# A change to a kernel

A Trainium2 kernel in raw Bass. Each change is traced through the code before it is run; then its result is given, and at the end why.

## The inputs

From the reference program:

~~~python
kernel_name = 'mk_cond_seq_d1_seqx_r2_4a9d24'
_drawn_inputs = setup_inputs
def setup_inputs(seed: int=0):
    np.random.seed(seed)
    _w = jnp.asarray
    def _rec_inputs():
        import jax
        import jax.numpy as jnp
        _rk = jax.random.key(seed)
        x = 7.22e-05 + 1 * jax.random.normal(jax.random.fold_in(_rk, 1), (2, 2048, 512), jnp.float32)
        _lenS = 2048 - jax.random.randint(jax.random.fold_in(_rk, 7), (2,), 0, max(1, 2048 // 4) + 1, jnp.int32)
        _lenS2 = 2048 - jax.random.randint(jax.random.fold_in(_rk, 8), (2,), 0, max(1, 2048 // 4) + 1, jnp.int32)
        cond_1024 = 0.0061147 + 1.02565 * jax.random.normal(jax.random.fold_in(_rk, 11), (2, 512), jnp.float32)
        return (x, cond_1024)
    x, cond_1024 = _rec_inputs()
    def _L0_cond_setup():
        import jax, jax.numpy as jnp
        import numpy as np
        B, L, D, NH, MLP = (4, 1024, 512, 16, 2048)
        KD = D // NH
        EPS = 1e-05
        def layer_norm(x, scale=None):
            mu = jnp.mean(x, axis=-1, keepdims=True)
            var = jnp.var(x, axis=-1, keepdims=True)
            y = (x - mu) * jax.lax.rsqrt(var + EPS)
            return y * scale if scale is not None else y
        def rotary_pos_emb(x):
            dim, seq = (x.shape[-1], x.shape[-2])
            inv_freqs = 10000.0 ** (-jnp.arange(0, dim, 2, dtype=jnp.float32) / dim)
            grid = jnp.arange(seq, dtype=jnp.float32)[:, None] * inv_freqs[None, :]
            sin = jnp.repeat(jnp.sin(grid), 2, axis=-1)
            cos = jnp.repeat(jnp.cos(grid), 2, axis=-1)
            x1, x2 = (x[..., ::2], x[..., 1::2])
            xs = jnp.stack([-x2, x1], axis=-1).reshape(x.shape)
            return x * cos + xs * sin
        key = jax.random.key(seed)
        ks = jax.random.split(key, 11)
        def lin(k, fan_in, fan_out):
            return jax.random.normal(k, (fan_in, fan_out), jnp.float32) / np.sqrt(fan_in)
        return {'x': jax.random.normal(ks[0], (B, L, D), jnp.float32), 't_emb': jax.random.normal(ks[1], (B, 1, D), jnp.float32), 'w_scale': lin(ks[2], D, D), 'w_offset': lin(ks[3], D, D), 'wq': lin(ks[4], D, D), 'wk': lin(ks[5], D, D), 'wv': lin(ks[6], D, D), 'wo': lin(ks[7], D, D), 'mlp_ln_scale': jnp.ones((D,), jnp.float32), 'w1': lin(ks[8], D, MLP), 'w2': lin(ks[9], MLP, D)}
    _L0_cond_all = _L0_cond_setup()
    _L0_cond_in = {k: v for k, v in _L0_cond_all.items() if k in ('w_scale', 'w_offset', 'wq', 'wk', 'wv', 'wo', 'mlp_ln_scale', 'w1', 'w2')}
    del _L0_cond_all
    return {'x': x, 'cond_1024': cond_1024, 'L0_cond_w_scale': _L0_cond_in['w_scale'], 'L0_cond_w_offset': _L0_cond_in['w_offset'], 'L0_cond_wq': _L0_cond_in['wq'], 'L0_cond_wk': _L0_cond_in['wk'], 'L0_cond_wv': _L0_cond_in['wv'], 'L0_cond_wo': _L0_cond_in['wo'], 'L0_cond_mlp_ln_scale': _L0_cond_in['mlp_ln_scale'], 'L0_cond_w1': _L0_cond_in['w1'], 'L0_cond_w2': _L0_cond_in['w2']}
def setup_inputs(seed=0):
    import zlib
    import numpy as np
    out = dict(_drawn_inputs(seed))
    spreads = {'L0_cond_mlp_ln_scale': (1.0, 0.2)}
    factors = {'L0_cond_w_scale': 2.711, 'L0_cond_wq': 4.07, 'L0_cond_wk': 4.092}
    for name, (base, spread) in spreads.items():
        noise = np.random.default_rng([zlib.crc32(name.encode()), seed]).standard_normal(out[name].shape)
        drawn = base * np.exp(spread * noise) if base else spread * noise
        out[name] = jnp.asarray(drawn.astype(out[name].dtype))
    for name, factor in factors.items():
        out[name] = (out[name] * factor).astype(out[name].dtype)
    return out
~~~

## The kernel

This version passes the check below. Parts that the changes do not touch are left out, as marked.

~~~python
from contextlib import ExitStack
import numpy as np
import concourse.bass as bass
from concourse import mybir
F32 = mybir.dt.float32
F32R = mybir.dt.float32r
ALU = mybir.AluOpType
ACT = mybir.ActivationFunctionType
AX = mybir.AxisListType
P = 128
BATCH, SEQ, D, HEADS, MLP = 2, 2048, 512, 16, 2048
KD = D // HEADS
EPS = 1e-5
T = BATCH * SEQ
CH = 512
NCHUNK = T // CH
TT = CH // P
CT = D // P
FT = MLP // P
G = P // KD
JT = SEQ // P
IC = SEQ // CH
NATT = BATCH * CT * IC
# ... lines 24 to 30 left out
def qkv_stage(nc, x, cond, w_scale, w_offset, wq, wk, wv, cos, sin, ident, qk_d, v_d):
    ctx = ExitStack()
    with ctx:
        def sb(name, shape, dt=F32):
            return ctx.enter_context(nc.sbuf_tensor("a_" + name, shape, dt))
        def sem(name):
            return ctx.enter_context(nc.semaphore("a_" + name))
# ... lines 38 to 40 left out
        TILES = 2 * CT
        BANKS = TILES + TT
        PR = 4
# ... lines 44 to 58 left out
        id_t = sb("id_t", [P, P])
# ... lines 60 to 65 left out
        proj = ctx.enter_context(nc.psum_tensor("a_proj", [P, PR, CH], F32))
        turned = ctx.enter_context(nc.psum_tensor("a_turned", [P, CT, CH], F32))
# ... lines 68 to 94 left out
        with nc.Block() as block:
            @block.sync
            def _(sp):
                for s in (*rot_stored, *v_stored):
                    sp.sem_inc(s, 16)
                sp.dma_start(cond_t[:], cond).then_inc(consts_in, 16)
                sp.dma_start(id_t[:], ident).then_inc(consts_in, 16)
# ... lines 102 to 117 left out
                def chunk(c, par, i, last):
                    if not last:
# ... lines 120 to 126 left out
                    for a in range(TT):
                        sp.wait_ge(proj_out, BANKS * c + TILES + a + 1 + PR)
# ... lines 129 to 135 left out
            def _(act):
                act.sem_inc(proj_out, PR)
                act.wait_ge(mod_mm, 2)
                act.activation(mod[:].rearrange("p w k b -> p (w k b)"), turned[:, 0, 0:2 * CT * BATCH], ACT.Copy).then_inc(mod_done, 1)
# ... lines 140 to 143 left out
                def modulate(c, b):
                    for k in range(CT):
                        act.wait_ge(turned_done, CT * c + k + 1)
                        act.wait_ge(h_split, CT * c + k + 1)
                        act.activation(h_full[:, k % 2], turned[:, k], ACT.Identity, bias=mod[:, 1, k, bass.ds(b, 1)],
                                       scale=mod[:, 0, k, bass.ds(b, 1)]).then_inc(h_full_done, 1)
                def split_w(n):
                    act.wait_ge(w_in_loaded[n % 2], 16 * (n // 2 + 1))
                    for k in range(CT):
                        act.activation(w[:, n - 2, HI, k], w_in[:, n % 2, k], ACT.Copy).then_inc(w_hi, 1)
# ... lines 154 to 157 left out
                def chunk(c, par, i, last):
                    if not last:
                        norm_std(c + 1)
                    for m in range(TILES):
                        act.wait_ge(proj_done, BANKS * c + m + 1)
                        act.wait_ge(swapped, TILES * c + m + 1)
                        act.wait_ge(cos_done, TILES * c + m + 1)
                        act.activation(raw[:, m % RR], proj[:, m % PR], ACT.Copy,
# ... lines 166 to 169 left out
                    if not last:
                        modulate(c + 1, (i + par) // 2)
                    for a in range(TT):
                        act.wait_ge(proj_done, BANKS * c + TILES + a + 1)
                        act.wait_ge(v_stored[a % 2], 16 * (TT // 2 * c + a // 2) + 16)
                        act.activation(v_out[:, a % 2], proj[:, (TILES + a) % PR], ACT.Copy).then_inc(proj_out, 1)
                def high(c, m):
# ... lines 177 to 179 left out
                    act.activation(rot_s[:, s, HI], rot[:, m % RR], ACT.Copy).then_inc(rot_hi, 1)
                chunks_in_pairs(act, NCHUNK // 2, chunk)
            @block.vector
            def _(dve):
                dve.sem_inc(xn_done, TT + 1)
                dve.sem_inc(rot_done, RR)
                dve.sem_inc(h_split, 2)
                dve.sem_inc(swapped, RR)
# ... lines 188 to 217 left out
                def chunk(c, par, i, last):
                    if not last:
                        norm(c + 1, 1 - par)
                    at = (c % IC) * CH
                    for m in range(TILES):
                        k = TILES * c + m
                        s = m % RR
                        dve.wait_ge(proj_out, BANKS * c + m + 1 + PR)
                        dve.wait_ge(rot_done, k + 1)
                        dve.nop(nofuse=True)
                        nc.vector.stream_shuffle(swap[:, s], raw[:, s], [lane ^ 1 for lane in range(KD)]).then_inc(swapped, 1)
                        dve.wait_ge(swapped, k + 1 + RR)
                        nc.vector.tensor_tensor(swap[:, s], swap[:, s], sin_t[:, bass.ds(at, CH)], ALU.mult).then_inc(sin_done, 1)
                        dve.wait_ge(sin_done, k + 1)
                        dve.wait_ge(cos_done, k + 1 + RR)
                        dve.wait_ge(rot_lo, k + 1)
                        nc.vector.tensor_tensor(rot[:, s], swap[:, s], by_cos[:, s], ALU.add).then_inc(rot_done, 1)
                    if not last:
                        split_h(c + 1, 1 - par)
                chunks_in_pairs(dve, NCHUNK // 2, chunk)
            @block.gpsimd
            def _(pool):
                pool.sem_inc(cos_done, RR)
                pool.sem_inc(rot_lo, RR)
                pool.wait_ge(consts_in, 64)
                def low(c, m):
                    pool.wait_ge(rot_hi, TILES * c + m + 1)
                    s = m % SR
                    nc.gpsimd.tensor_tensor(rot_s[:, s, LO], rot[:, m % RR], rot_s[:, s, HI].bitcast(F32),
                                            ALU.subtract).then_inc(rot_lo, 1)
                def chunk(c, par, i, last):
                    at = (c % IC) * CH
                    for m in range(TILES):
                        pool.wait_ge(proj_out, BANKS * c + m + 1 + PR)
                        pool.wait_ge(rot_done, TILES * c + m + 1)
                        pool.nop(nofuse=True)
                        nc.gpsimd.tensor_tensor(by_cos[:, m % RR], raw[:, m % RR], cos_t[:, bass.ds(at, CH)],
                                                ALU.mult).then_inc(cos_done, 1)
                        if m:
                            low(c, m - 1)
                    low(c, TILES - 1)
                chunks_in_pairs(pool, NCHUNK // 2, chunk)
            @block.tensor
            def _(pe):
                pe.wait_ge(consts_in, 64)
                for n in range(2):
                    pe.wait_ge(w_in_loaded[n], 16)
                    for k in range(CT):
                        at = (n * CT + k) * BATCH
                        for kk in range(CT):
                            mm = pe.matmul(turned[:, 0, at:at + BATCH], w_in[:, n, kk, k * P:(k + 1) * P],
                                           cond_t[:, kk, :], start=kk == 0, stop=kk == CT - 1)
                    mm.then_inc(mod_mm, 1)
                def turn(c):
                    pe.wait_ge(xn_done, (TT + 1) * (c + 2))
                    for k in range(CT):
                        for a in range(TT):
                            mm = pe.transpose(turned[:, k, a * P:(a + 1) * P], xn[:, a, k * P:(k + 1) * P], id_t[:])
                        mm.then_inc(turned_done, 1)
                pe.wait_ge(mod_done, 1)
                turn(0)
                def chunk(c, par, i, last):
                    pe.wait_ge(h_split, CT * (c + 1) + 2)
                    for m in range(TILES):
                        wi = m // CT
                        pe.wait_ge(w_lo, CT * (wi + 1))
                        pe.wait_ge(proj_out, BANKS * c + m + 1)
                        cols = bass.ds((m % CT) * P, P)
                        for k in range(CT):
                            for n, (x1, x2) in enumerate(((HI, HI), (HI, LO), (LO, HI))):
                                mm = pe.matmul(proj[:, m % PR], w[:, wi, x1, k, cols], h[:, par, x2, k],
                                               start=k == 0 and n == 0, stop=k == CT - 1 and n == 2)
                        mm.then_inc(proj_done, 1)
                    if not last:
                        turn(c + 1)
                    pe.wait_ge(w_lo, 3 * CT)
                    for a in range(TT):
                        pe.wait_ge(proj_out, BANKS * c + TILES + a + 1)
                        rows = bass.ds(a * P, P)
                        for k in range(CT):
                            for n, (x1, x2) in enumerate(((HI, HI), (HI, LO), (LO, HI))):
                                mm = pe.matmul(proj[:, (TILES + a) % PR], h[:, par, x1, k, rows], w[:, 2, x2, k],
                                               start=k == 0 and n == 0, stop=k == CT - 1 and n == 2)
                        mm.then_inc(proj_done, 1)
                chunks_in_pairs(pe, NCHUNK // 2, chunk)
def attention_stage(nc, qk_d, v_d, ident, y_d):
    ctx = ExitStack()
    with ctx:
        def sb(name, shape, dt=F32):
            return ctx.enter_context(nc.sbuf_tensor("b_" + name, shape, dt))
        def sem(name):
            return ctx.enter_context(nc.semaphore("b_" + name))
        ROWS = 3 * KD
        UNITS = G * TT
        AHEAD = 4
# ... lines 313 to 324 stand in the diff
        q_max = sb("q_max", [ROWS, G, CH], F32R)
        q_main = sb("q_main", [ROWS + 2, 2, G, CH], F32R)
        v_t = sb("v_t", [P, JT, P])
        weight = sb("weight", [P, ER, G, CH])
        sum_pool = sb("sum_pool", [P, 2, G, CH])
        sum_dve = sb("sum_dve", [P, G, CH])
        ones = sb("ones", [P, KD])
        id_t = sb("id_t", [P, P])
        half_max = sb("half_max", [P, UNITS, 2])
        top = sb("top", [P, UNITS])
        top_s = sb("top_s", [P, 2, UNITS], F32R)
        top_row = sb("top_row", [UNITS, 2, P])
        y_raw = sb("y_raw", [P, CH])
        sum_turned = sb("sum_turned", [P, CH // KD, KD])
# ... lines 339 to 348 stand in the diff
        q_max_in = [sem(f"q_max_in{g}") for g in range(G)]
        k_max_in = [sem(f"k_max_in{g}") for g in range(G)]
        kv_in = [sem(f"kv_in{j}") for j in range(IC)]
        top_in = [sem(f"top_in{i}") for i in range(2)]
        main_done = sem("main_done")
        exp_done = sem("exp_done")
        wide_done = sem("wide_done")
        wide_read = sem("wide_read")
        top_done = sem("top_done")
# ... lines 358 to 364 stand in the diff
        y_stored = [sem(f"y_stored{i}") for i in range(2)]
        def slot(n, s, g):
            last = isinstance(n, int) and n == NATT - 1
# ... lines 368 to 373 stand in the diff
            return left > (1 if s + AHEAD >= UNITS else 0)
        def chunks(eng, chunk):
            chunk(0, 0, 0, NATT - 1)
            chunk(1, 1, 0, NATT - 2)
            with eng.Fori(1, NATT // 2 - 1) as i:
                chunk(2 * i, 0, i, NATT)
                chunk(2 * i + 1, 1, i, NATT)
            chunk(NATT - 2, 0, NATT // 2 - 1, 1)
            chunk(NATT - 1, 1, NATT // 2 - 1, 0)
        def stack(name, n):
            for r, part in enumerate((HI, HI, LO) if name == "q" else (HI, LO, HI)):
                src = qk_d[0 if name == "q" else 1][n][part]
                yield slice(r * KD, (r + 1) * KD), src.rearrange("(g d) t -> d g t", d=KD)
        with nc.Block() as block:
            @block.sync
            def _(sp):
                for s in y_stored:
                    sp.sem_inc(s, 16)
                sp.dma_start(id_t[:], ident).then_inc(id_in, 16)
                def load_q_max(n, g):
                    for rows, src in stack("q", n):
                        sp.dma_start(q_max[rows, g].bitcast(F32), src[:, g]).then_inc(q_max_in[g], 16)
                def load_k_max(quad, g):
                    for r, part in enumerate((HI, LO, HI)):
                        src = qk_d[1][bass.ds(IC * quad, IC), part, g * KD:(g + 1) * KD, :].rearrange("j d t -> d j t")
                        sp.dma_start(k_max[r * KD:(r + 1) * KD, g].bitcast(F32).rearrange("d (j t) -> d j t", t=CH),
                                     src).then_inc(k_max_in[g], 16)
                def load_q_main(n, par):
                    for rows, src in stack("q", n):
                        sp.dma_start(q_main[rows, par].bitcast(F32), src).then_inc(q_main_in[par], 16)
                def load_kv(quad, j):
                    for rows, src in stack("k", IC * quad + j):
                        sp.dma_start(k_main[rows, :, j * CH:(j + 1) * CH].bitcast(F32), src).then_inc(kv_in[j], 16)
                    src = v_d[bass.ds((quad // CT) * JT + TT * j, TT), :, bass.ds((quad % CT) * P, P)]
                    sp.dma_start(v_t[:, TT * j:TT * (j + 1)], src.rearrange("j p d -> p j d")).then_inc(kv_in[j], 16)
                def load_top(par):
                    for part in (HI, LO):
                        row = q_main[ROWS + part:ROWS + part + 1, par].bitcast(F32)
                        sp.dma_start(row.rearrange("o g (i t) -> o (g i) t", t=P), top_row[:, part]).then_inc(top_in[par], 16)
                def store_y(quad, ic, par):
                    sp.dma_start(y_d[(quad // CT) * (IC * CT) + ic * CT + quad % CT], y_out[:, par]).then_inc(y_stored[par], 16)
                for g in range(G):
                    load_k_max(0, g)
                    load_q_max(0, g)
                for j in range(IC):
                    load_kv(0, j)
                load_q_main(0, 0)
# ... lines 421 to 427 stand in the diff
                    quad = n // IC
                    if left:
                        sp.wait_ge(main_done, 2 + SLOTS * n)
# ... lines 431 to 437 stand in the diff
                        if g == 1 and not (isinstance(n, int) and n == 0):
                            sp.wait_ge(y_done, n + 1)
                            store_y(quad if ic else quad - 1, (ic - 1) % IC, 1 - par)
                        if g and left and ic == IC - 1:
# ... lines 442 to 448 stand in the diff
                            load_kv(quad + 1, IC - 1)
                for ic in range(IC):
                    chunk(ic, ic, NATT)
                with sp.Fori(1, NATT // IC - 1) as quad:
                    for ic in range(IC):
                        chunk(IC * quad + ic, ic, NATT)
                for ic in range(IC):
                    chunk(NATT - IC + ic, ic, IC - 1 - ic)
                sp.wait_ge(y_done, NATT + 1)
                store_y(NATT // IC - 1, IC - 1, 1)
                for s in y_stored:
# ... lines 460 to 477 stand in the diff
                        old, when = (s - ER) % JT, n - (s < ER)
                        if old in POOL_TILES:
# ... lines 480 to 494 stand in the diff
            def _(dve):
                dve.sem_inc(wide_read, 2)
# ... lines 497 to 550 stand in the diff
                pool.sem_inc(pool_sum, POOL_ADDS)
                pool.sem_inc(y_done, 1)
# ... lines 553 to 567 stand in the diff
                        nc.gpsimd.tensor_tensor(sum_pool[:, par], first, weight[:, t % ER], ALU.add).then_inc(pool_sum, 1)
                chunks(pool, chunk)
                finish(NATT - 1, 1, NATT // 2 - 1)
# ... lines 571 to 660 stand in the diff
        def sb(name, shape, dt=F32):
            return ctx.enter_context(nc.sbuf_tensor("c_" + name, shape, dt))
        def sem(name):
            return ctx.enter_context(nc.semaphore("c_" + name))
        SPLIT_AT = {2: 0, 4: 1, 6: 2, 8: 3}
        WO_AT = {4: 0, 6: 1, 8: 2, 10: 3}
        ADD_AT = {5: 0, 7: 1, 9: 2, 11: 3}
        NORM_AT = 12
        PIECES = CT + CT * CT + FT
        GROUP = CT + FT // CT
        wo_s = sb("wo_s", [P, 2, CT, D], F32R)
        w1_s = sb("w1_s", [P, 2, CT, MLP], F32R)
        w2_s = sb("w2_s", [P, 2, FT, D], F32R)
        scale = sb("scale", [P, CT])
        id_t = sb("id_t", [P, P])
        eps = sb("eps", [P, 1])
        x1 = sb("x1", [P, 2, TT, D])
        xn = sb("xn", [P, TT, D])
        y_s = sb("y_s", [P, 2, 2, CT, P], F32R)
        stats = sb("stats", [P, TT, 6])
        mv = sb("mv", [P, TT, 2])
        std = sb("std", [P, TT])
        rstd = sb("rstd", [P, TT])
        h = sb("h", [P, 2, CT, CH], F32R)
        act_f = sb("act_f", [P, 2, CH])
        act_s = sb("act_s", [P, 2, 2, CH], F32R)
        up_ps = ctx.enter_context(nc.psum_tensor("c_up_ps", [P, 2, CH], F32))
        aux_ps = ctx.enter_context(nc.psum_tensor("c_aux_ps", [P, 2, CH], F32))
        out_ps = ctx.enter_context(nc.psum_tensor("c_out_ps", [P, TT, D], F32))
        consts_in = sem("consts_in")
        eps_set = sem("eps_set")
        piece_in = [sem(f"piece_in{i}") for i in range(TT)]
        piece_hi = sem("piece_hi")
        piece_lo = sem("piece_lo")
        x_in = [sem(f"x_in{i}") for i in range(2)]
        y_in = [sem(f"y_in{i}") for i in range(TT)]
        y_hi = sem("y_hi")
        y_split = sem("y_split")
        wo_done = sem("wo_done")
        x1_done = sem("x1_done")
        stats_in = sem("stats_in")
        stats_done = sem("stats_done")
        std_done = sem("std_done")
        xn_done = sem("xn_done")
        turned = sem("turned")
        h_hi = sem("h_hi")
        h_split = sem("h_split")
        up_done = sem("up_done")
        gelu_done = sem("gelu_done")
        act_hi = sem("act_hi")
        act_split = sem("act_split")
        down_done = sem("down_done")
        out_done = sem("out_done")
        stored = [sem(f"stored{i}") for i in range(2)]
        x_v = x.rearrange("b (c a p) d -> (b c) p a d", a=TT, p=P)
        out_v = out.rearrange("b (c a p) d -> (b c) p a d", a=TT, p=P)
        y_v = y_d.rearrange("(c q) p t -> c p q t", q=CT)
        pieces = [(wo[k * P:(k + 1) * P, :], wo_s[:, HI, k], wo_s[:, LO, k]) for k in range(CT)]
        for j in range(CT):
            cols = slice(j * D, (j + 1) * D)
            pieces += [(w1[k * P:(k + 1) * P, cols], w1_s[:, HI, k, cols], w1_s[:, LO, k, cols]) for k in range(CT)]
            for f in range(FT // CT * j, FT // CT * (j + 1)):
                pieces.append((w2[f * P:(f + 1) * P, :], w2_s[:, HI, f], w2_s[:, LO, f]))
        def group(j):
            return range(CT + GROUP * j, CT + GROUP * (j + 1))
        def chunks(eng, chunk):
            chunk(0, 0)
            with eng.Fori(0, NCHUNK // 2 - 1) as i:
                chunk(2 * i + 1, 1)
                chunk(2 * i + 2, 0)
            chunk(NCHUNK - 1, 1)
        def is_last(c):
            return isinstance(c, int) and c == NCHUNK - 1
        def is_first(c):
            return isinstance(c, int) and c == 0
        with nc.Block() as block:
            @block.sync
            def _(sp):
                for s in stored:
                    sp.sem_inc(s, 16)
                sp.dma_start(id_t[:], ident).then_inc(consts_in, 16)
# ... lines 742 to 759 left out
                def chunk(c, par):
                    if not is_first(c):
                        store(c - 1, 1 - par)
                    if not is_last(c):
                        sp.wait_ge(turned, CT * (c + 1))
# ... lines 765 to 776 left out
            def _(act):
                act.sem_inc(gelu_done, 2)
                act.wait_ge(consts_in, 32)
                act.wait_ge(eps_set, 1)
                def piece_high(k):
                    act.wait_ge(piece_in[k % TT], 16 * (k // TT + 1))
                    act.activation(pieces[k][1], x1[:, 1, k % TT], ACT.Copy).then_inc(piece_hi, 1)
# ... lines 784 to 786 left out
                def h_high(c):
                    for k in range(CT):
                        act.wait_ge(turned, CT * c + k + 1)
                        act.activation(h[:, HI, k], aux_ps[:, k % 2], ACT.Copy, scale=scale[:, k:k + 1]).then_inc(h_hi, 1)
# ... lines 791 to 796 left out
                def chunk(c, par):
                    for f in range(FT):
# ... lines 799 to 804 left out
                        act.activation(act_s[:, f % 2, HI], act_f[:, f % 2], ACT.Copy).then_inc(act_hi, 1)
# ... lines 806 to 814 left out
            def _(dve):
                dve.sem_inc(h_split, 2)
                dve.sem_inc(act_split, 2)
                dve.sem_inc(out_done, TT)
# ... lines 819 to 887 left out
            def _(pe):
                pe.sem_inc(wo_done, 2)
                pe.sem_inc(down_done, 2)
                pe.wait_ge(consts_in, 32)
                TERMS = ((HI, HI), (HI, LO), (LO, HI))
                def project(c, a):
# ... lines 894 to 896 left out
                    for k in range(CT):
                        for n, (s1, s2) in enumerate(TERMS):
                            mm = pe.matmul(aux_ps[:, a % 2], y_s[:, a % 2, s1, k], wo_s[:, s2, k],
                                           start=k == 0 and n == 0, stop=k == CT - 1 and n == 2)
                    mm.then_inc(wo_done, 1)
                def turn(c, k):
                    if k == 0:
                        pe.wait_ge(xn_done, (TT + 1) * (c + 1))
                    if k >= 2:
                        pe.wait_ge(h_split, CT * c + k + 1)
                    for a in range(TT):
                        mm = pe.transpose(aux_ps[:, k % 2, a * P:(a + 1) * P], xn[:, a, k * P:(k + 1) * P], id_t[:])
                    mm.then_inc(turned, 1)
                def up(c, f):
# ... lines 911 to 915 left out
                    for k in range(CT):
                        for n, (s1, s2) in enumerate(TERMS):
                            mm = pe.matmul(up_ps[:, f % 2], w1_s[:, s1, k, f * P:(f + 1) * P], h[:, s2, k],
                                           start=k == 0 and n == 0, stop=k == CT - 1 and n == 2)
                    mm.then_inc(up_done, 1)
                def down(c, f):
# ... lines 922 to 924 left out
                    for a in range(TT):
                        for n, (s1, s2) in enumerate(TERMS):
                            mm = pe.matmul(out_ps[:, a], act_s[:, f % 2, s1, a * P:(a + 1) * P], w2_s[:, s2, f],
                                           start=f == 0 and n == 0, stop=f == FT - 1 and n == 2)
                    mm.then_inc(down_done, 1)
# ... lines 930 to 932 left out
                for k in range(CT):
                    turn(0, k)
                def chunk(c, par):
                    more = not is_last(c)
                    for f in range(FT):
# ... lines 938 to 940 left out
                        if f == FT - 1 and more:
                            turn(c + 1, 0)
                            turn(c + 1, 1)
                        if f:
                            down(c, f - 1)
                    if more:
                        turn(c + 1, 2)
                        turn(c + 1, 3)
                    down(c, FT - 1)
                chunks(pe, chunk)
def tables():
    inv = np.float32(10000.0) ** (-np.arange(0, KD, 2, dtype=np.float32) / np.float32(KD))
    grid = np.repeat(inv.astype(np.float32), 2)[:, None] * np.arange(SEQ, dtype=np.float32)[None, :]
    sign = np.tile(np.array([-1.0, 1.0], np.float32), KD // 2)[:, None]
    return np.tile(np.cos(grid), (G, 1)), np.tile(np.sin(grid) * sign, (G, 1)), np.eye(P, dtype=np.float32)
def layer_kernel(nc, x, cond, w_scale, w_offset, wq, wk, wv, wo, ln_scale, w1, w2, cos, sin, ident, out):
    qk_d = nc.dram_tensor("qk_scratch", (2, NATT, 2, P, CH), F32, kind="Internal").ap()
    v_d = nc.dram_tensor("v_scratch", (T // P, P, D), F32, kind="Internal").ap()
    y_d = nc.dram_tensor("y_scratch", (NATT, P, CH), F32, kind="Internal").ap()
# ... lines 960 to 983 left out
~~~

## The check

Each version is built for the chip and then run in the instruction-level simulator with its race detector on. The run must end, and the outputs must be finite and agree with the reference within bounds. A version can fail by a data race, a semaphore race, a deadlock, NaN or inf, wrong values, a read of memory that it has not written, or a refusal by the build. The simulator fills memory that was never written with NaN and refuses most reads of bytes that still belong to an earlier tile. The race detector takes semaphore waits and drains, with what follows from them, as order. Queue order serves between TensorE's matmuls and transposes, except in the row-tile case below; on another engine it does not order a compute instruction's write after an earlier compute instruction's read, whatever the distance. It also counts as data races, when nothing orders them, two engines on one PSUM bank and 32-partition quadrant, reads included; two matmuls from different row tiles of one tiling mode into one bank and quadrant; and two Pool instructions in which different Q7 cores both read or both write the same 16 partitions, the cores being counted from each operand's start partition. A wait on an engine's compute instruction covers its earlier compute instructions. Most reads of SBUF or PSUM bytes last written under another tensor's name are refused, padding included.

## Change 1, to the kernel above

~~~diff
--- before.py
+++ after.py
@@ -313,12 +313,14 @@
         ER = 8
         TURN_AT = 13
         OUT_AT = 2
-        POOL_TILES = (0, 1, 3, 5, 6, 8, 9, 11, 13, 14)
-        DVE_TILES = (2, 4, 7, 10)
+        POOL_TILES = (0, 1, 3, 5, 6, 8, 9, 10, 12, 13)
+        DVE_TILES = (2, 4, 7, 11)
         PE_TILES = tuple(t for t in range(JT) if t not in POOL_TILES + DVE_TILES)
         POOL_ADDS = len(POOL_TILES) - 1
         DVE_ADDS = G * (len(DVE_TILES) - 1)
+        BANKS = 3
         SLOTS = G * JT + 2
+        WIDE_SLOTS = 2 * UNITS + 1
         HALF = SEQ // 2
         k_main = sb("k_main", [ROWS + 2, G, SEQ], F32R)
         k_max = sb("k_max", [ROWS, G, SEQ], F32R)
@@ -339,10 +341,9 @@
         inverse_c = sb("inverse_c", [P, CH // KD])
         inverse = sb("inverse", [P, CH])
         y_out = sb("y_out", [P, 2, CH])
-        logits = ctx.enter_context(nc.psum_tensor("b_logits", [P, 2, CH], F32))
+        logits = ctx.enter_context(nc.psum_tensor("b_logits", [P, BANKS, CH], F32))
         wide = ctx.enter_context(nc.psum_tensor("b_wide", [P, 2, HALF], F32))
         y_ps = ctx.enter_context(nc.psum_tensor("b_y_ps", [P, CH], F32))
-        sum_ps = ctx.enter_context(nc.psum_tensor("b_sum_ps", [P, CH], F32))
         id_in = sem("id_in")
         consts = sem("consts")
         q_main_in = [sem(f"q_main_in{i}") for i in range(2)]
@@ -358,7 +359,6 @@
         y_steps = sem("y_steps")
         pool_sum = sem("pool_sum")
         dve_sum = sem("dve_sum")
-        sum_done = sem("sum_done")
         y_copied = sem("y_copied")
         inv_steps = sem("inv_steps")
         y_done = sem("y_done")
@@ -368,6 +368,20 @@
             return 2 + SLOTS * n + G * s + g + (2 if s > TURN_AT and not last else 0)
         def turn_slot(n, part):
             return 2 + SLOTS * n + G * (TURN_AT + 1) + part
+        def bank(n, s, g):
+            return slot(n if isinstance(n, int) else 0, s, g) % BANKS
+        def wide_slot(n, s, half):
+            before = 2 * (UNITS + AHEAD) - 1 + WIDE_SLOTS * n
+            with_sums = s > OUT_AT or (s == OUT_AT and half) or (isinstance(n, int) and n == 0)
+            return before + 2 * s + half + (1 if with_sums else 0)
+        def sums_slot(n):
+            if isinstance(n, int) and n >= NATT - 2:
+                return wide_slot(NATT - 2, UNITS - AHEAD - 1, 1) + 1 + n - (NATT - 2)
+            return wide_slot(n + 1, OUT_AT, 1) - 1
+        def pair_of(n, par, s, half):
+            return wide_slot(n if isinstance(n, int) else 2 + par, s, half) % 2
+        def sums_pair(n, par):
+            return sums_slot((n if isinstance(n, int) else 2 + par) - 1) % 2
         def adds_of(tiles, t):
             return max(tiles.index(t), 1)
         def has_unit(s, left):
@@ -421,7 +435,7 @@
                 for g in range(G):
                     sp.wait_ge(wide_done, 2 * TT * (g + 1))
                     load_q_max(1, g)
-                sp.wait_ge(exp_done, 4)
+                sp.wait_ge(exp_done, 2 + BANKS)
                 load_top(0)
                 def chunk(n, ic, left):
                     par = ic % 2
@@ -431,7 +445,8 @@
                         load_q_main(n + 1, 1 - par)
                     for g in range(G):
                         if left > 1:
-                            sp.wait_ge(wide_done, 2 * (UNITS * (n + 1) + TT * (g + 1)))
+                            last_unit = TT * (g + 1) - 1
+                            sp.wait_ge(wide_done, wide_slot(n, last_unit - AHEAD, 1) + 1 if g else wide_slot(n, 0, 0))
                             load_q_max(n + 2, g)
                             if ic == IC - 2:
                                 load_k_max(quad + 1, g)
@@ -442,7 +457,7 @@
                             sp.wait_ge(y_steps, JT * n + TT * g + ER)
                             load_kv(quad + 1, g - 1)
                     if left:
-                        sp.wait_ge(exp_done, turn_slot(n, 1) + 3)
+                        sp.wait_ge(exp_done, turn_slot(n, 1) + 1 + BANKS)
                         load_top(1 - par)
                         if ic == IC - 1:
                             sp.wait_ge(y_steps, JT * (n + 1) + ER)
@@ -460,18 +475,17 @@
                     sp.wait_ge(s, 16 * NATT // 2 + 16)
             @block.scalar
             def _(act):
-                act.sem_inc(exp_done, 2)
+                act.sem_inc(exp_done, BANKS)
                 act.sem_inc(y_copied, 1)
-                def turned(k, part):
+                def turned(k, part, b):
                     act.wait_ge(main_done, k + 1)
-                    act.activation(top_row[:, part], logits[0:UNITS, k % 2 if isinstance(k, int) else part, 0:P],
-                                   ACT.Copy).then_inc(exp_done, 1)
+                    act.activation(top_row[:, part], logits[0:UNITS, b, 0:P], ACT.Copy).then_inc(exp_done, 1)
                 def copy_y(n):
                     act.wait_ge(y_steps, JT * (n + 1) + ER)
                     act.wait_ge(y_done, n + 1)
                     act.activation(y_raw[:], y_ps[:], ACT.Copy).then_inc(y_copied, 1)
                 for part in (HI, LO):
-                    turned(part, part)
+                    turned(part, part, part)
                 def chunk(n, par, i, left):
                     for s in range(JT):
                         act.wait_ge(y_steps, JT * n + s + 1)
@@ -480,15 +494,16 @@
                             act.wait_ge(pool_sum, POOL_ADDS * when + adds_of(POOL_TILES, old) + POOL_ADDS)
                         if old in DVE_TILES:
                             act.wait_ge(dve_sum, DVE_ADDS * when + G * adds_of(DVE_TILES, old) + DVE_ADDS)
+                        if old in PE_TILES and not (isinstance(when, int) and when < 0):
+                            act.wait_ge(wide_read, sums_slot(when) + 3)
                         for g in range(G):
+                            if g == 2 and s == 0 and not (isinstance(n, int) and n == 0):
+                                copy_y(n - 1)
                             act.wait_ge(main_done, slot(n, s, g) + 1)
-                            act.activation(weight[:, s % ER, g], logits[:, g % 2], ACT.Exp).then_inc(exp_done, 1)
-                        if s == 0 and not (isinstance(n, int) and n == 0):
-                            copy_y(n - 1)
+                            act.activation(weight[:, s % ER, g], logits[:, bank(n, s, g)], ACT.Exp).then_inc(exp_done, 1)
                         if s == TURN_AT and left:
                             for part in (HI, LO):
-                                act.wait_ge(main_done, turn_slot(n, part) + 1)
-                                act.activation(top_row[:, part], logits[0:UNITS, part, 0:P], ACT.Copy).then_inc(exp_done, 1)
+                                turned(turn_slot(n, part), part, turn_slot(0, part) % BANKS)
                 chunks(act, chunk)
                 copy_y(NATT - 1)
             @block.vector
@@ -497,54 +512,54 @@
                 dve.sem_inc(dve_sum, DVE_ADDS)
                 nc.vector.memset(ones[:], 1.0).then_inc(consts, 1)
                 nc.vector.memset(k_main[ROWS:ROWS + 2].bitcast(F32), -1.0).then_inc(consts, 1)
-                def maximum(k, u, half):
+                def maximum(k, pair, u, half):
                     dve.wait_ge(wide_done, k + 1)
-                    nc.vector.reduce_max(half_max[:, u, half:half + 1], wide[:, half], AX.X).then_inc(wide_read, 1)
+                    nc.vector.reduce_max(half_max[:, u, half:half + 1], wide[:, pair], AX.X).then_inc(wide_read, 1)
                 def add(n, k, g):
                     t = DVE_TILES[k]
-                    dve.wait_ge(exp_done, slot(n, t, g) + 3)
-                    if k == 1:
-                        dve.wait_ge(sum_done, n + 2)
-                    else:
+                    dve.wait_ge(exp_done, slot(n, t, g) + 1 + BANKS)
+                    if k > 1:
                         dve.wait_ge(dve_sum, DVE_ADDS * (n + 1) + G * (k - 2) + g + 1)
                     first = weight[:, DVE_TILES[0] % ER, g] if k == 1 else sum_dve[:, g]
                     nc.vector.tensor_tensor(sum_dve[:, g], first, weight[:, t % ER, g], ALU.add).then_inc(dve_sum, 1)
-                def tops(n):
-                    dve.wait_ge(wide_read, 2 * UNITS * (n + 1) + 2)
+                def tops(n, k):
+                    dve.wait_ge(wide_read, k + 3)
                     nc.vector.tensor_tensor(top[:], half_max[:, :, 0], half_max[:, :, 1], ALU.max).then_inc(top_done, 1)
                     dve.wait_ge(top_done, 3 * n + 1)
                     nc.vector.tensor_copy(top_s[:, HI], top[:]).then_inc(top_done, 1)
                     dve.wait_ge(top_done, 3 * n + 2)
                     nc.vector.tensor_tensor(top_s[:, LO], top[:], top_s[:, HI].bitcast(F32), ALU.subtract).then_inc(top_done, 1)
-                def turn_sums(n):
-                    dve.wait_ge(sum_done, n + 3)
-                    nc.vector.transpose(sum_turned[:].rearrange("p b c -> p (b c)"), sum_ps[:]).then_inc(inv_steps, 1)
+                def turn_sums(n, pair):
+                    dve.wait_ge(wide_done, sums_slot(n) + 1)
+                    nc.vector.transpose(sum_turned[:].rearrange("p b c -> p (b c)"), wide[:, pair, 0:CH]).then_inc(wide_read, 1)
                 def invert_sums(n):
-                    dve.wait_ge(inv_steps, 3 * n + 1)
+                    dve.wait_ge(wide_read, sums_slot(n) + 3)
                     dve.wait_ge(y_done, n + 1)
                     nc.vector.reciprocal(inverse_c[:], sum_turned[:, :, 0]).then_inc(inv_steps, 1)
-                    dve.wait_ge(inv_steps, 3 * n + 2)
+                    dve.wait_ge(inv_steps, 2 * n + 1)
                     nc.vector.transpose(inverse[:].rearrange("p (b c) -> p b c", c=KD),
                                         inverse_c[:].unsqueeze(2).broadcast_to([P, CH // KD, KD])).then_inc(inv_steps, 1)
                 for u in range(UNITS + AHEAD):
                     if u == UNITS:
-                        tops(0)
-                    maximum(2 * u, u % UNITS, 0)
-                    maximum(2 * u + 1, u % UNITS, 1)
+                        tops(0, 2 * UNITS - 1)
+                    for half in range(2):
+                        maximum(2 * u + half, half, u % UNITS, half)
                 def chunk(n, par, i, left):
                     adds = [(k, g) for k in range(1, len(DVE_TILES)) for g in range(G)]
                     for s in range(JT):
                         for half in range(2):
                             if has_unit(s, left):
-                                maximum(2 * (UNITS * (n + 1) + s + AHEAD) + half, (s + AHEAD) % UNITS, half)
-                            if s == OUT_AT + 1 and not (isinstance(n, int) and n == 0):
-                                turn_sums(n - 1) if half == 0 else invert_sums(n - 1)
-                            if adds and DVE_TILES[adds[0][0]] < s and (half or len(adds) >= JT - s):
+                                maximum(wide_slot(n, s, half), pair_of(n, par, s, half), (s + AHEAD) % UNITS, half)
+                            if adds and DVE_TILES[adds[0][0]] < s and (half == 0 or len(adds) >= JT - s):
                                 add(n, *adds.pop(0))
+                            if s == OUT_AT and half == 0 and not (isinstance(n, int) and n == 0):
+                                turn_sums(n - 1, sums_pair(n, par))
+                            if s == OUT_AT and half == 1 and not (isinstance(n, int) and n == 0):
+                                invert_sums(n - 1)
                         if left and s + AHEAD == UNITS - 1:
-                            tops(n + 1)
+                            tops(n + 1, wide_slot(n, s, 1))
                 chunks(dve, chunk)
-                turn_sums(NATT - 1)
+                turn_sums(NATT - 1, sums_slot(NATT - 1) % 2)
                 invert_sums(NATT - 1)
             @block.gpsimd
             def _(pool):
@@ -553,15 +568,16 @@
                 def finish(n, par, i):
                     pool.wait_ge(y_copied, n + 2)
                     pool.wait_ge(y_stored[par], 16 * i + 16)
-                    pool.wait_ge(inv_steps, 3 * n + 3)
+                    pool.wait_ge(inv_steps, 2 * n + 2)
                     nc.gpsimd.tensor_tensor(y_out[:, par], y_raw[:], inverse[:], ALU.mult).then_inc(y_done, 1)
                 def chunk(n, par, i, left):
                     for k, t in enumerate(POOL_TILES[1:], 1):
                         if k == 2 and not (isinstance(n, int) and n == 0):
                             finish(n - 1, 1 - par, i - 1 + par)
-                        pool.wait_ge(exp_done, slot(n, t, G - 1) + 3)
+                        pool.wait_ge(exp_done, slot(n, t, G - 1) + 1 + BANKS)
                         if k == 1:
-                            pool.wait_ge(sum_done, n + 1)
+                            if not (isinstance(n, int) and n < 2):
+                                pool.wait_ge(wide_read, sums_slot(n - 2) + 3)
                         else:
                             pool.wait_ge(pool_sum, POOL_ADDS * n + k - 1 + POOL_ADDS)
                         first = weight[:, POOL_TILES[0] % ER] if k == 1 else sum_pool[:, par]
@@ -571,90 +587,81 @@
             @block.tensor
             def _(pe):
                 pe.sem_inc(y_steps, ER)
-                pe.sem_inc(sum_done, 2)
                 pe.wait_ge(consts, 2)
                 pe.wait_ge(id_in, 16)
-                def max_part(k, n, u, half, part):
+                def max_half(k, pair, n, u, half):
                     g, a = u // TT, u % TT
-                    if a == 0 and half == part == 0:
+                    if a == 0 and half == 0:
                         pe.wait_ge(q_max_in[g], 48 * (n + 1))
                         pe.wait_ge(k_max_in[g], 48 * (n // IC + 1))
-                    if part == 0:
-                        pe.wait_ge(wide_read, k + 1)
-                    at = half * HALF + part * CH
-                    mm = pe.matmul(wide[:, half, part * CH:(part + 1) * CH], q_max[:, g, a * P:(a + 1) * P],
-                                   k_max[:, g, at:at + CH], start=True, stop=True)
-                    if part:
-                        mm.then_inc(wide_done, 1)
-                def turn(k, n, part):
+                    pe.wait_ge(wide_read, k + 1)
+                    for part in range(2):
+                        at = half * HALF + part * CH
+                        mm = pe.matmul(wide[:, pair, part * CH:(part + 1) * CH], q_max[:, g, a * P:(a + 1) * P],
+                                       k_max[:, g, at:at + CH], start=True, stop=True)
+                    mm.then_inc(wide_done, 1)
+                def turn(k, n, part, b):
                     if part == 0:
                         pe.wait_ge(top_done, 3 * (n + 1))
                     pe.wait_ge(exp_done, k + 1)
-                    pe.transpose(logits[0:UNITS, part, 0:P], top_s[:, part].bitcast(F32), id_t[:]).then_inc(main_done, 1)
+                    pe.transpose(logits[0:UNITS, b, 0:P], top_s[:, part].bitcast(F32), id_t[:]).then_inc(main_done, 1)
                 def main(n, par, s, g):
                     pe.wait_ge(exp_done, slot(n, s, g) + 1)
-                    pe.matmul(logits[:, g % 2], k_main[:, g, s * P:(s + 1) * P], q_main[:, par, g],
+                    pe.matmul(logits[:, bank(n, s, g)], k_main[:, g, s * P:(s + 1) * P], q_main[:, par, g],
                               start=True, stop=True).then_inc(main_done, 1)
                 def with_v(n, s):
-                    pe.wait_ge(exp_done, slot(n, s, G - 1) + 3)
+                    pe.wait_ge(exp_done, slot(n, s, G - 1) + 1 + BANKS)
                     if s == 0:
                         pe.wait_ge(y_copied, n + 1)
                     for g in range(G):
                         head = slice(g * KD, (g + 1) * KD)
                         mm = pe.matmul(y_ps[head], v_t[:, s, head], weight[:, s % ER, g], start=s == 0, stop=s == JT - 1)
-                    if s in PE_TILES:
-                        if s == PE_TILES[0]:
-                            if not (isinstance(n, int) and n == 0):
-                                pe.wait_ge(inv_steps, 3 * n - 2)
+                    mm.then_inc(y_steps, 1)
+                def sums(n, par, pair):
+                    pe.wait_ge(wide_read, sums_slot(n) + 1)
+                    pe.wait_ge(dve_sum, DVE_ADDS * (n + 1) + DVE_ADDS)
+                    pe.wait_ge(pool_sum, POOL_ADDS * (n + 1) + POOL_ADDS)
+                    parts = [weight[:, t % ER] for t in PE_TILES] + [sum_dve, sum_pool[:, par]]
+                    for k, part in enumerate(parts):
                         for g in range(G):
-                            mm = pe.matmul(sum_ps[g * KD:(g + 1) * KD], ones[:], weight[:, s % ER, g],
-                                           start=s == PE_TILES[0], stop=False)
-                    mm.then_inc(y_steps, 1)
-                def sums(n, par):
-                    pe.wait_ge(pool_sum, POOL_ADDS * (n + 1) + POOL_ADDS)
-                    pe.wait_ge(dve_sum, DVE_ADDS * (n + 1) + DVE_ADDS)
-                    for part, last in ((sum_pool[:, par], False), (sum_dve[:], True)):
-                        for g in range(G):
-                            mm = pe.matmul(sum_ps[g * KD:(g + 1) * KD], ones[:], part[:, g],
-                                           start=False, stop=last)
-                    mm.then_inc(sum_done, 1)
+                            mm = pe.matmul(wide[g * KD:(g + 1) * KD, pair, 0:CH], ones[:], part[:, g],
+                                           start=k == 0, stop=k == len(parts) - 1)
+                    mm.then_inc(wide_done, 1)
                 for u in range(UNITS + AHEAD):
                     if u == UNITS + 2:
                         for part in (HI, LO):
-                            turn(part, 0, part)
+                            turn(part, 0, part, part)
                     for half in range(2):
-                        for part in range(2):
-                            max_part(2 * u + half, u // UNITS, u % UNITS, half, part)
+                        max_half(2 * u + half, half, u // UNITS, u % UNITS, half)
                 def chunk(n, par, i, left):
+                    first = isinstance(n, int) and n == 0
+                    def max_of_step(s, half):
+                        if has_unit(s, left):
+                            u = s + AHEAD
+                            max_half(wide_slot(n, s, half), pair_of(n, par, s, half), n + 1 + u // UNITS, u % UNITS, half)
                     pe.wait_ge(q_main_in[par], 48 * (i + 1))
                     pe.wait_ge(top_in[par], 32 * (i + 1))
                     for s in range(JT):
                         if s % TT == 0:
                             pe.wait_ge(kv_in[s // TT], 64 * (n // IC + 1))
-                        if has_unit(s, left):
-                            u = s + AHEAD
-                            k = 2 * (UNITS * (n + 1) + u)
-                            unit = (n + 1 + u // UNITS, u % UNITS)
-                            main(n, par, s, 0)
-                            main(n, par, s, 1)
-                            for half in range(2):
-                                for part in range(2):
-                                    max_part(k + half, *unit, half, part)
-                            main(n, par, s, 2)
-                            main(n, par, s, 3)
-                        else:
-                            for g in range(G):
-                                main(n, par, s, g)
+                        main(n, par, s, 0)
+                        main(n, par, s, 1)
+                        max_of_step(s, 0)
                         if s:
                             with_v(n, s - 1)
-                        if s == OUT_AT and not (isinstance(n, int) and n == 0):
-                            sums(n - 1, 1 - par)
+                        elif not first:
+                            with_v(n - 1, JT - 1)
+                        if s == OUT_AT and not first:
+                            sums(n - 1, 1 - par, sums_pair(n, par))
+                        main(n, par, s, 2)
+                        main(n, par, s, 3)
+                        max_of_step(s, 1)
                         if s == TURN_AT and left:
                             for part in (HI, LO):
-                                turn(turn_slot(n, part), n + 1, part)
-                    with_v(n, JT - 1)
+                                turn(turn_slot(n, part), n + 1, part, turn_slot(0, part) % BANKS)
                 chunks(pe, chunk)
-                sums(NATT - 1, 1)
+                with_v(NATT - 1, JT - 1)
+                sums(NATT - 1, 1, sums_slot(NATT - 1) % 2)
 def mlp_stage(nc, x, y_d, wo, ln_scale, w1, w2, ident, out):
     ctx = ExitStack()
     with ctx:
~~~

### Trace

1. Hunks in order.
- Constants: POOL_TILES and DVE_TILES change; BANKS = 3 and WIDE_SLOTS = 33 are new.
- PSUM: `logits` has 3 banks; `sum_ps` and semaphore `sum_done` go.
- Helpers: `bank`, `wide_slot`, `sums_slot`, `pair_of`, `sums_pair`.
- SP: new thresholds on `exp_done` and `wide_done`.
- ACT: three-bank ring, `copy_y` moved between g=1 and g=2 of step 0, a `wide_read` wait for PE tiles.
- DVE: `turn_sums` reads `wide` and increments `wide_read`; `inv_steps` gets 2 per n; adds are rescheduled.
- Pool: waits `wide_read` and `2 * n + 2`.
- PE: `max_half`, sums placed in `wide`, `with_v` of tile 15 deferred to the next chunk.

2. Space. `logits` takes 3 banks, `wide` 2 x 1024 fp32 = 4, and `y_ps` 1, so 8 in all. The tile tuples leave PE_TILES = (14, 15); 10 + 4 + 2 = 16, each tile once. POOL_ADDS = 9, DVE_ADDS = 12.

3. Logits ring. Is the bank always slot mod 3? SLOTS = 66 is divisible by 3, so `bank` with n=0 is right for a symbolic n. Steps run 2+4s+g: s=13 ends at 57, turns take 58 and 59 (banks 1, 2), s=14 starts at 60. For n=31 the s=14 slot is 2+2046+56, bank 1 after bank 0. `exp_done` starts at 3, so `exp_done >= k+1` means slot k-3 was read. The prologue uses banks 0 and 1, then main slot 2 uses bank 2. Consumers wait slot+4 and SP waits 5 after the two prologue turns. These agree.

4. Wide numbering. The prologue takes slots 0..39. n=0 has `with_sums` true throughout: 40..71. For n=1, before = 72: s=2 half 0 is 76, sums(0) is 77, s=2 half 1 is 78, s=15 half 1 is 104; n=2 starts at 105. PE issues max half 0, `with_v`, `sums`, mains, max half 1. DVE takes half 0, `turn_sums`, half 1. The orders match. At n=30, `left` is 1, so units stop at s=11: 39+990+23+1 = 1053. sums(30) is 1054 and sums(31) 1055. For symbolic n, 33n has the parity of par, as `2 + par` gives. sums(29) is `wide_slot(30,2,1)-1`, also reached by the general form.

5. Does a wide pair get overwritten before its read? `wide_read` starts at 2, and PE waits k+1, which needs slot k-2 read. `sums` waits `sums_slot(n) + 1`, the same form. It writes only columns 0:CH of the pair, on all four quadrants; `turn_sums` reads just those. Each g is its own quadrant and has start at k=0, so no group clears another's bits, as the Trainium skill's PSUM page gives the zero region. Closed.

6. Weight ring. PE now reads tiles 14 and 15 at s=2 of the next chunk; their ring places are 6 and 7. ACT overwrites them at s=6 and 7. Does anything hold ACT? `act.wait_ge(wide_read, sums_slot(when) + 3)`: for n=1, 80, reached only when slot 77 has been read, hence after the sum matmuls. n=0 is skipped with when=-1, rightly. Pool and DVE tiles keep their waits with the new indices. For s=15, old=7 needs `dve_sum` 12n+8+12, the second group of adds.

7. DVE adds. 12 entries: two at s=5, one each at s=6 and 7 (k=1 finished), then k=2 at s=8..11 and k=3 at s=12..15, the second-half condition failing each time (7 against 8 at s=8). The list is empty at s=15 half 0. The wait `sum_done` before k=1 is gone: may `sum_dve` be overwritten while PE reads it? DVE first passes `turn_sums(n-1)` at s=2, whose wait `wide_done >= sums_slot(n-1)+1` covers all sum matmuls. That also orders the write after the k=3 adds, since PE waited for `dve_sum`.

8. DVE scratch. `invert_sums` waits `wide_read >= sums_slot+3`; only DVE increments it after the start, and the max of half 1 comes later on the same engine, so 80 implies slot 77 done. The VectorE page says its pipeline flush does not make a read after write safe, so the wait is needed and present. The next `turn_sums` overwrites `sum_turned` after DVE has waited `inv_steps >= 2n+1`, which covers the reciprocal's read. `inverse` and `inverse_c` are guarded by `y_done >= n+1`. `half_max` is read by the first op of `tops`, followed by a `top_done` wait. `tops(n+1, wide_slot(n,11,1))` waits for exactly the last unit; in the prologue it waits 34.

9. Pool. `sum_pool[par]` is rewritten at n after `wide_read >= sums_slot(n-2)+3`; n=0 and 1 have no earlier reader. `finish(n-1)` waits `inv_steps >= 2n`, which invert(n-1) brings.

10. SP. `load_q_max(n+2, 0)` waits `wide_slot(n,0,0)`: 40 at n=0, 72 at n=1, each one past the previous chunk's last slot, so units 0..3 of n+1 are read. g=1..3 wait for s=3, 7, 11 half 1, units 7, 11, 15. `k_max` loads follow the same waits. `load_kv` of the last quarter waits `with_v(n,15)`, which also follows main(n,15,*).

11. Can the deferred `with_v` deadlock? PE in chunk n+1 needs `q_main_in`, `top_in` and `kv_in[0]` before it, and while `left` is set also `q_max_in[1]` and `k_max_in[1]`. SP issues `load_top` and `load_kv(quad+1,0)` before it waits for `with_v(n,15)`, and `kv_in[3]` is needed only at s=12. ACT's `copy_y(n-1)` sits after exps (0,0) and (0,1); PE needs only earlier exps for main(0,0), main(0,1) and `with_v(n-1,15)`. `copy_y` also needs finish(n-2), done in Pool chunk n-1. `with_v(n,0)` at s=1 waits `y_copied >= n+1`, brought by that copy, so `y_ps` is safe.

12. The remaining cycle: DVE stops at s=2 for PE `sums(n-1)`, which needs Pool and DVE adds of n-1, all finished from exps up to tile 13. Invert(n-1) needs finish(n-2), not finish(n-1). ACT at s=6 waits for turn_sums(n-1), while PE reaches s=2 with exps only of steps 0 and 1. Pool at k=2 waits DVE s=2 half 1; ACT first needs that Pool add at s=11 (old=3). SP's y_done wait at g=1 comes after s=3. No cycle. At n=31 the final `turn_sums` waits slot 1055, after `with_v(31,15)` and `sums`, and invert needs `y_done` 32, given by finish(30).

13. Operands. `sum_dve` enters the parts list as a handle and is indexed `[:, g]`, the form its own adds use. The transpose source is 128 x 512 fp32, the shape it had in `sum_ps`. All four mm outputs per part start at quadrants 0/32/64/96, with full K, so one row tile. No removed name remains in the printed lines.

14. Weighing: no fault is found. The riskiest new access is PE's late read of tiles 14 and 15, closed by `act.wait_ge(wide_read, sums_slot(when) + 3)`; next the unguarded-looking first DVE add, closed by `turn_sums`. The forecast is a pass.

Verdict before the run: it passes the check (chance of passing: 90 in 100).

### Result

The version passed the check.

## Why change 1 passed

A near version failed with a data race:

~~~text
PsumBankConflict: PSUM bank conflict (core 0): Activation READ(b_logits) and the earlier PE WRITE(b_logits) both use PSUM bank 0, partitions 0-31, and nothing orders them: the earlier instruction is PE instruction #7997 and engine Activation is only synchronized with PE instructions through #7996.
Prior Instruction I-8770 :  PE Matmult wait:S[b_exp_done]>=2105 out=[dt.float32@b_logits_set:[[1536, 128], [1, 512]]] in=[dt.float32r@b_q_main_set+2048:[[4096, 98], [1, 512]], dt.float32r@b_k_main_set+1792:[[8192, 98], [1, 128]]] start_tensor_calc=True stop_tensor_calc=True tile_size=(128, 128) tile_position=(0, 0)  update:S[b_main_done]++1
[cut]
~~~

From that version to this one:

~~~diff
--- before.py
+++ after.py
@@ -370,5 +370,5 @@
             return 2 + SLOTS * n + G * (TURN_AT + 1) + part
         def bank(n, s, g):
-            return slot(0, s, g) % BANKS
+            return slot(n if isinstance(n, int) else 0, s, g) % BANKS
         def wide_slot(n, s, half):
             before = 2 * (UNITS + AHEAD) - 1 + WIDE_SLOTS * n
~~~

It holds because every logits slot keeps its own turn in a ring of three banks. PE waits `slot(n, s, g) + 1` on `exp_done`, which starts at 3, so only slot k-3 is known to be read. The bank must therefore be the slot number mod 3.

SLOTS = 66 is divisible by 3, so n = 0 can stand in for a symbolic n. The exception is n = 31: it has no turn slots, and `slot` drops the extra 2 for s > 13. The line `slot(n if isinstance(n, int) else 0, s, g) % BANKS` passes that integer through.

The near version used `slot(0, s, g)`. At n = 31, slot 2103 (s=13, g=3) takes bank 0. Slot 2104 (s=14, g=0) should take bank 1, but the near line computes 60 % 3 = 0. The message names a PE write to bank 0 that waits for 2105, which is slot 2104 and guarantees reads only through slot 2101. The Activation read is ordered through PE #7996 and not #7997, so it is likely the exp of slot 2103.

The deciding rule comes from the PSUM page and the message: two engines on one bank and quadrant need an order between them.

The trace in hindsight. Step 3 decided it: it computed the last chunk separately, "2+2046+56, bank 1 after bank 0", which is 2104 and exactly where the near version broke. Steps 4 to 6 recount correctly: slots 77, 78, 104, 1053 to 1055, and the threshold 80. Step 7's add schedule, 2+1+1+4+4 = 12, also holds.

Step 12 is too broad in "SP's y_done wait at g=1 comes after s=3": that `wide_done` wait stands under `if left > 1`, so n = 30 and 31 lack it. The conclusion is unaffected.

The pass settles in the simulator the deferred `with_v` and the late reads of tiles 14 and 15. No chip run is shown.

To carry over. When a ring's bank index is computed from one fixed stand-in iteration for every n, as n = 0 here, check that the slots per iteration divide by the ring size. Then recompute the index for any peeled iteration that skips slots.
